# A change to a kernel

A Trainium2 kernel in raw Bass. Each change is traced through the code before it is run; then its result is given, and at the end why.

## The inputs

From the reference program:

~~~python
kernel_name = 'mk_gnn_ffn_d1_gnn_r8_7a2eb6'
~~~

The reference program's inputs, by name, type and shape:

~~~text
x: float32 [1250, 1024]
src: int32 [40000]
dst: int32 [40000]
L0_gnn_W_self0: float32 [1024, 1024]
L0_gnn_W_neigh0: float32 [1024, 1024]
L0_gnn_b0: float32 [1024]
L0_gnn_W_self1: float32 [1024, 1024]
L0_gnn_W_neigh1: float32 [1024, 1024]
L0_gnn_b1: float32 [1024]
L0_ffn_rw1: float32 [1024, 1024]
L0_ffn_rb1: float32 [1024]
L0_ffn_rw2: float32 [1024, 8]
L0_ffn_rb2: float32 [8]
L0_ffn_ew1: float32 [8, 1024, 256]
L0_ffn_eb1: float32 [8, 256]
L0_ffn_ew2: float32 [8, 256, 1024]
L0_ffn_eb2: float32 [8, 1024]
~~~

## The kernel

This version passes the check below. Parts that the changes do not touch are left out, as marked.

~~~python
from contextlib import ExitStack
import concourse.bass as bass
from concourse import mybir
F32 = mybir.dt.float32
F32R = mybir.dt.float32r
BF16 = mybir.dt.bfloat16
F16 = mybir.dt.float16
I32 = mybir.dt.int32
U16 = mybir.dt.uint16
ALU = mybir.AluOpType
ACT = mybir.ActivationFunctionType
AX = mybir.AxisListType
ds = bass.ds
N = 1250
D = 1024
P = 125
NT = N // P
KT = D // 128
E = 40000
NCH = E // P
G = 4
W = 25
NW = N // W
KW = NT * W
SPAN = 1024
EXACT = 4096.0
FAST = NCH // G + NW
ROUNDS = NCH // G
GROUPS = ((0, 4), (4, 4), (8, 2))
COLS = ((0, 418), (418, 416), (834, 416))
NX = 8
HID = 256
TOP = 2
M = 256
# ... lines 35 to 40 stand in the diff
    deepest = max(lag for lag, _ in stages)
    loops = (n - deepest - 1) // 2
    def plain(t):
        for lag, part in stages:
# ... lines 45 to 55 left out
def skewed(e, n, head, tail):
    pipeline(e, n, (0, head), (1, tail))
def build(nc, I, out):
    ctx = ExitStack()
    with ctx:
        prog = {k: [] for k in ("sync", "scalar", "vector", "gpsimd", "tensor")}
        def on(engine):
            return prog[engine].append
        def sem(name):
            return ctx.enter_context(nc.semaphore(name))
        top = nc.sbuf_base + (-nc.sbuf_base) % 32
        R_H, R_A, R_ACC, R_SLAB, R_WORK = (top + x for x in (0, 80000, 130016, 155040, 179616))
        R_CONST = R_WORK + 25344
        class Region:
            def __init__(self, at):
                self.at = at
            def __call__(self, name, shape, dt):
                t = nc.alloc_sbuf_tensor_at(name, shape, dt, offset=self.at)
                size = 2 if dt in (BF16, F16, U16) else 4
                for s in shape[1:]:
                    size *= s
                self.at += size + (-size) % 32
                return t
        C = Region(R_CONST)
        ident = C("ident", [128, 128], F32)
        ones = C("ones", [128, 128], F32)
        bias = C("bias", [128, 3, KT], F32)
# ... lines 83 to 85 left out
        stats = C("stats", [P, 2, 2, 6], F32)
        rstd = C("rstd", [P, 2, 4], F32)
# ... lines 88 to 90 left out
        H = Region(R_H)
        h_hi = H("h_hi", [128, KT, N], F32R)
# ... lines 93 to 95 left out
        S = Region(R_WORK)
# ... lines 97 to 115 left out
        earlier = S("earlier", [NW, NW], F32)
# ... lines 117 to 120 left out
        S = Region(R_ACC + 16384)
        d_rows = S("d_rows", [80, 4, P], I32)
        s_rows = S("s_rows", [80, 4, P], I32)
        d_rowf = S("d_rowf", [80, 4, P], F32)
        s_rowf = S("s_rowf", [80, 4, P], F32)
        S = Region(R_CONST + 3072)
# ... lines 127 to 134 stand in the diff
        w_lo = L("w_lo", [128, 2, KT, 128], F32R)
        L = Region(R_WORK)
        yT = L("yT", [128, N], F32)
        self_part = L("self_part", [128, N], F32)
        dinv_row = L("dinv_row", [128, N], F32)
        y_hi = L("y_hi", [P, NT, 128], F32R)
        y_lo = L("y_lo", [P, NT, 128], F32R)
        L = Region(R_ACC)
# ... lines 143 to 154 stand in the diff
        ids_i = S("ids_i", [128, NS * SUB], I32)
        id_now = S("id_now", [128, 2, SUB], I32)
        slot_now = S("slot_now", [P, 2, TOP], I32)
        sloti = S("sloti", [P, TOP, NT], I32)
        weight = S("weight", [P, TOP, NT], F32)
        step_x = S("step_x", [1, NS], I32)
        taken = S("taken", [P, NX], F32)
        S = Region(R_WORK)
        before = S("before", [P, P], F32)
# ... lines 164 to 169 left out
        less = S("less", [P, NT, NX], F32)
# ... lines 171 to 183 left out
        S = Region(R_H)
        w1_raw = S("w1_raw", [128, 2, KT, HID], F32)
        w1_hi = S("w1_hi", [128, 2, KT, HID], F32R)
        w1_lo = S("w1_lo", [128, 2, KT, HID], F32R)
        w2_raw = S("w2_raw", [128, 2, HK, D], F32)
        w2_hi = S("w2_hi", [128, 2, HK, D], F32R)
        w2_lo = S("w2_lo", [128, 2, HK, D], F32R)
        x_rows = S("x_rows", [128, 2, SUB, D], F32)
        xt_hi = S("xt_hi", [128, 2, KT, M], F32R)
        xt_lo = S("xt_lo", [128, 2, KT, M], F32R)
# ... lines 194 to 203 stand in the diff
        r_rows = S("r_rows", [P, 2, D], F32)
        y_rows = S("y_rows", [P, 2, D], F32)
        ps = ctx.enter_context(nc.psum_tensor("ps", [128, 8, 512], F32))
        o_d = nc.dram_tensor("o_d", (NS * M, D), F32, kind="Internal").ap()
        h1_d = nc.dram_tensor("h1_d", (KT, 128, N), F32, kind="Internal").ap()
        x2_d = nc.dram_tensor("x2_d", (N, D), F32, kind="Internal").ap()
        t_d = nc.dram_tensor("t_d", (N, D), F32, kind="Internal").ap()
        r_d = nc.dram_tensor("r_d", (N, D), F32, kind="Internal").ap()
# ... lines 212 to 216 left out
        def wait_apart(e, sem, value):
            e.wait_ge(sem, value)
            e.sem_inc(s_none, 1)
        @on("gpsimd")
        def _(e):
            e.memset(ident[:], 0.0).then_inc(s_id, 1)
            e.wait_ge(s_id, 1)
            e.affine_select(out=ident[:], in_=ident[:], compare_op=ALU.not_equal, fill=1.0, base=0,
                            pattern=[[-1, 128]], channel_multiplier=1).then_inc(s_id, 1)
            e.memset(ones[:], 1.0).then_inc(s_ones, 1)
            e.memset(epst[:], EPS).then_inc(s_ones, 1)
        @on("sync")
        def _(e):
            e.dma_start(s_rows[:], I["src"].rearrange("(t p n) -> p t n", p=80, n=P)).then_inc(s_small[1], 16)
            for b, name in enumerate(("L0_gnn_b0", "L0_gnn_b1", "L0_ffn_rb1")):
                e.dma_start(bias[:, b, :], I[name].rearrange("(k p) -> p k", p=128),
                            allow_slow_non_contiguous=True).then_inc(s_small[3 + b], 16)
# ... lines 234 to 242 left out
        def _(e):
            e.dma_start(d_rows[:], I["dst"].rearrange("(t p n) -> p t n", p=80, n=P)).then_inc(s_small[0], 16)
            e.dma_start(d_seq[:], I["dst"].rearrange("(p n) -> p n", p=P)).then_inc(s_seq, 16)
            e.wait_ge(s_dn, 1)
            e.dma_start(d_next[0:P - 1, :], I["dst"][1:1 + (P - 1) * NCH].rearrange("(p n) -> p n", p=P - 1)).then_inc(s_next, 16)
            e.dma_start(d_next[P - 1:P, 0:NCH - 1], I["dst"][1 + (P - 1) * NCH:E].rearrange("(p n) -> p n", p=1)).then_inc(s_next, 16)
# ... lines 249 to 329 left out
        def _(e):
            e.wait_ge(s_id, 2)
            e.wait_ge(s_ones, 1)
            def turn(i, rows):
                e.wait_ge(s_ecast, i + 1)
                for t in range(4):
                    mm = e.transpose(ps[0:P, i, 80 * t:80 * t + 80], rows[:, t, :], ident[0:80, 0:80])
# ... lines 337 to 339 left out
            for bank, row in ((2, 0), (3, P - 1)):
                mm = e.matmul(ps[0:NW, bank, 0:NCH], ident[0:P, row:row + 1].to_broadcast([P, NW]), dcol[:],
# ... lines 342 to 350 left out
            for at, t in ((0, past), (256, past_d)):
                mm = e.matmul(ps[0:P, 5, at:at + FAST], ones[0:NW, 0:P], t[:], start=True, stop=True)
# ... lines 353 to 361 left out
        def product(e, bank, u, wait, full):
            for c, (a, w) in enumerate(COLS):
# ... lines 364 to 366 left out
                for k in range(KT):
                    for wt, ht in passes:
                        n += 1
                        mm = e.matmul(ps[:, bank + c, 0:w], wt[:, u, k, :], ht[:, k, a:a + w],
# ... lines 371 to 373 left out
        def first_slabs(tag, w_self, w_neigh, loadable, splittable):
# ... lines 375 to 379 left out
            def _(e):
                loadable(e)
                for u, w in enumerate((w_neigh, w_self)):
                    e.dma_start(w_raw[:, u, :, :], view(w)[:, :, 0:128]).then_inc(w_in[u], 16)
            @on("gpsimd")
            def _(e):
                splittable(e)
                for u in range(2):
                    split_slab(e, u, w_in[u], 16, w_ok[u])
                    rest_slab(e, u, w_ok[u], 1)
# ... lines 390 to 396 stand in the diff
            xr = sem(f"{tag}_xr")
# ... lines 398 to 417 stand in the diff
                return h[:, 4 * g:4 * g + 4, ds(i * P, P)]
            @on("vector")
            def _(e):
                free(e)
# ... lines 422 to 428 stand in the diff
                def low(i, u, q):
                    for g in range(2):
                        e.wait_ge(hi, 2 * i + g + 1)
                        e.tensor_tensor(part_of(h_lo, i, g), bank(u, g), part_of(h_hi, i, g).bitcast(F32),
                                        ALU.subtract).then_inc(lo, 1)
                def inverse(i, u, q):
                    e.wait_ge(sq, i + 1)
                    e.reciprocal(rstd[:, u, 1:2], rstd[:, u, 0:1]).then_inc(st, 1)
                    e.wait_ge(st, 4 * i + 3)
                    e.scalar_tensor_tensor(out=rstd[:, u, 2:3], in0=mv[:, u, 0:1], scalar=-1.0,
                                           in1=rstd[:, u, 1:2], op0=ALU.mult, op1=ALU.mult).then_inc(st, 1)
                pipeline(e, NT, (0, moments), (2, low), (0, inverse))
            @on("scalar")
# ... lines 442 to 450 stand in the diff
                def high(i, u, q):
                    for g in range(2):
                        wait_apart(e, tp, 2 * i + g + 1 + 2)
                        e.activation(part_of(h_hi, i, g), bank(u, g), ACT.Copy).then_inc(hi, 1)
# ... lines 455 to 463 stand in the diff
            def _(e):
                free(e)
                e.sem_inc(tp, 2)
                e.sem_inc(lo, 4)
                def head(i, u, q):
                    e.wait_ge(xr, i + 3)
                    for g in range(2):
                        e.wait_ge(lo, 2 * i + g + 1)
                        for k in range(4):
                            mm = e.transpose(ps[:, 4 + 2 * u + g, k * P:k * P + P],
# ... lines 474 to 480 stand in the diff
        @on("gpsimd")
        def _(e):
            e.memset(adj_f, 0.0).then_inc(s_az, 1)
# ... lines 484 to 489 left out
        class Counts:
            def scalar(e, n, u, c, base):
                wait_apart(e, hot, n + 1)
                e.activation(src_now[:, u, :], scol[:, ds(c, G)], ACT.Copy)
                e.activation(key_now[:, u, :], key[:, ds(c, G)], ACT.Identity, bias=base).then_inc(now, 1)
# ... lines 495 to 506 left out
            def tensor(e, n, u):
                e.wait_ge(hot, n + 3)
                e.wait_ge(out_, n + 1)
                for g in range(G):
                    mm = e.matmul(ps[0:P, u, 0:KW], src_hot[:, u, g, :], key_hot[:, u, g, :], start=(g == 0), stop=(g == G - 1))
                mm.then_inc(prod, 1)
            def gpsimd(e, n, u, j):
                e.wait_ge(out_, n + 3)
                wait_apart(e, took, n + 2)
                cols = adj_f[:, :, ds(j * W, W)]
# ... lines 517 to 563 left out
        for engine in ("scalar", "vector", "gpsimd", "tensor"):
# ... lines 565 to 568 left out
        def sums(e, ones_, adj_):
            for c, (a, w) in enumerate(COLS):
                for k in range(NT):
                    mm = e.matmul(ps[:, 3 + c, 0:w], ones_, adj_[:, k, a:a + w], start=(k == 0), stop=(k == NT - 1))
                mm.then_inc(s_deg, 1)
        @on("tensor")
        def _(e):
            e.wait_ge(s_acc, 1)
            sums(e, ones_r[:], adj)
            e.wait_ge(s_big, 6)
            big = e.value_load(flagi[0:1, 1:2], min_val=0, max_val=1)
            with e.If(big):
                sums(e, ones[0:P, :], adj_f)
            with e.Else():
                e.sem_inc(s_deg, 3)
# ... lines 584 to 599 left out
        def layer(tag, slabs, b, last, free, h_ready, own_ready, meanwhile=None):
# ... lines 601 to 609 left out
            x_in = sem(f"{tag}_xin")
            st = sem(f"{tag}_st")
# ... lines 612 to 616 left out
            def _(e):
                with e.Fori(1, KT) as m:
                    for u, w in enumerate((w_neigh, w_self)):
                        e.wait_ge(w_ok[u], 2 * m)
                        e.dma_start(w_raw[:, u, :, :], view(w)[:, :, ds(m * 128, 128)]).then_inc(w_in[u], 16)
            @on("gpsimd")
            def _(e):
                with e.Fori(1, KT) as m:
                    for u, full, n in ((0, x_full, 3 * m), (1, z_full, 6 * m - 3)):
                        e.wait_ge(full, n)
                        split_slab(e, u, w_in[u], 16 * m + 16, w_ok[u])
                        rest_slab(e, u, w_ok[u], 2 * m + 1)
            @on("tensor")
            def _(e):
# ... lines 631 to 641 left out
                def turn(n0, source, partitions, width):
                    for g, (t, n) in enumerate(GROUPS):
                        e.wait_ge(t_free, n0 + g // 2)
                        for i in range(n):
                            mm = e.transpose(ps[0:P, 6 + g % 2, 128 * i:128 * i + 128],
                                             source[:, P * (t + i):P * (t + i + 1)], ident[:])
                        mm.then_inc(t_full, 1)
                def sums(m, parts, adj_):
                    for c, (a, w) in enumerate(COLS):
                        e.wait_ge(own_out, 3 * m + c + 1)
                        n = 0
                        for k in range(NT):
                            for y in parts:
                                n += 1
                                mm = e.matmul(ps[:, 3 + c, 0:w], y[:, k, :], adj_[:, k, a:a + w],
# ... lines 657 to 686 left out
            def _(e):
# ... lines 688 to 697 left out
                def own(m):
                    for c, (a, w) in enumerate(COLS):
                        e.wait_ge(z_full, 6 * m + c + 1)
                        wait_apart(e, sp_free, 3 * m + c + 1)
                        e.activation(self_part[:, a:a + w], ps[:, 3 + c, 0:w], ACT.Identity,
                                     bias=bias[:, b, ds(m, 1)]).then_inc(own_out, 1)
# ... lines 704 to 708 left out
                def store(m):
                    if not last:
                        e.wait_ge(u_done, 3 * m + 3)
                        e.dma_start(h1_d[ds(m, 1), :, :].rearrange("a p n -> p (a n)"), layer_out[:]).then_inc(st, 16)
                    else:
                        e.wait_ge(x2_ok, 3 * m + 3)
                        e.dma_start(x2_view[:, :, ds(m * 128, 128)], x2_slab[:]).then_inc(st, 16)
# ... lines 716 to 736 left out
            def _(e):
# ... lines 738 to 754 left out
                def residual(m):
                    e.wait_ge(x_in, 16 * m + 16)
                    e.wait_ge(st, 16 * m + 16)
                    for g, (t, n) in enumerate(GROUPS):
                        e.wait_ge(t_full, T * m + 3 + g + 1)
                        e.tensor_tensor(x2_slab[:, t:t + n, :], ps[0:P, 6 + g % 2, 0:128 * n].rearrange("p (k n) -> p k n", k=n),
                                        x_slab[:, t:t + n, :], ALU.add).then_inc(x2_ok, 1)
                        e.wait_ge(x2_ok, 3 * m + g + 1)
                        e.sem_inc(t_free, 1)
# ... lines 764 to 771 left out
                with e.Fori(1, KT - 1) as m:
                    step(m)
                step(KT - 1, final=True)
                if last:
                    residual(KT - 1)
            return dict(st=st, z_full=(z_full, 6 * KT), w_ok=w_ok, u_done=u_done)
# ... lines 778 to 784 stand in the diff
        def relu_low(e, k, source):
            e.wait_ge(h_h, k + 1)
# ... lines 787 to 793 stand in the diff
            for u in range(2):
                e.wait_ge(l0["w_ok"][u], 2 * KT)
# ... lines 796 to 821 stand in the diff
        r_ok = sem("r_ok")
        r_full = sem("r_full")
        rw1_view = I["L0_ffn_rw1"].rearrange("(k p) n -> p k n", p=128)
        @on("sync")
        def _(e):
            e.dma_start(rw2[:], I["L0_ffn_rw2"].rearrange("(k p) n -> p k n", p=128)).then_inc(s_small[2], 16)
            for u in range(2):
                e.wait_ge(l1["w_ok"][u], 2 * KT)
                e.dma_start(w_raw[:, u, :, :], rw1_view[:, :, 128 * u:128 * u + 128]).then_inc(r_in[u], 16)
        @on("gpsimd")
        def _(e):
            e.wait_ge(l1["z_full"][0], 6 * (KT - 1) + 3)
# ... lines 834 to 840 stand in the diff
        def normed(e):
            e.wait_ge(*ln2["lo"])
        @on("sync")
        def _(e):
            with e.Fori(1, KT // 2) as q:
                for u in range(2):
                    e.wait_ge(r_ok, 4 * q + 2 * u - 2)
                    e.dma_start(w_raw[:, u, :, :], rw1_view[:, :, ds(q * 256 + 128 * u, 128)]).then_inc(r_in[u], 16)
        @on("gpsimd")
        def _(e):
            with e.Fori(1, KT // 2) as q:
                for u in range(2):
                    e.wait_ge(r_full, 6 * q + 3 * u)
                    split_slab(e, u, r_in[u], 16 * q + 16, r_ok)
                    rest_slab(e, u, r_ok, 4 * q + 2 * u + 1)
        @on("tensor")
        def _(e):
# ... lines 858 to 864 left out
            def head(m, u, q):
                e.wait_ge(r_ok, 2 * m + 2)
                product(e, 3 * u, u, lambda c: e.wait_ge(r_hid, 3 * m + c + 1), r_full)
            def tail(m, u, q):
                e.wait_ge(r_hid, 3 * m + 3 + 6)
                for i in range(NT):
                    mm = e.matmul(ps[0:P, 6, NX * i:NX * i + NX], hidden[:, u, P * i:P * i + P],
# ... lines 872 to 876 left out
        def _(e):
            e.wait_ge(s_small[5], 16)
            normed(e)
            e.sem_inc(r_log, 2)
            def head(m, u, q):
                e.wait_ge(r_log, m + 1)
                for c, (a, w) in enumerate(COLS):
                    wait_apart(e, r_full, 3 * m + c + 1 + 3)
                    e.activation(hidden[:, u, a:a + w], ps[:, 3 * u + c, 0:w], ACT.Silu, bias=bias[:, 2, ds(m, 1)])\
                        .then_inc(r_hid, 1)
            e.wait_ge(r_zero, 2)
            skewed(e, KT, head, lambda m, u, q: None)
        @on("vector")
        def _(e):
# ... lines 891 to 920 stand in the diff
        g_ex = sem("g_ex")
        g_r = sem("g_r")
        g_cnt = sem("g_cnt")
        g_hot = sem("g_hot")
        g_ids = sem("g_ids")
# ... lines 926 to 936 stand in the diff
            e.memset(before[:], 1.0).then_inc(g_c, 1)
            e.iota(toki[:], [[P, NT]], base=0, channel_multiplier=1).then_inc(g_c, 1)
            e.iota(seqi[:], [[1, 128]], base=0, channel_multiplier=0).then_inc(g_c, 1)
            e.wait_ge(g_c, 4)
            e.affine_select(out=below[:], in_=below[:], compare_op=ALU.is_gt, fill=0.0, base=0,
                            pattern=[[1, NX], [-1, NX]], channel_multiplier=0).then_inc(g_c, 1)
# ... lines 943 to 947 left out
        def _(e):
# ... lines 949 to 959 left out
            e.tensor_tensor(less[:], logit[:], each(peak[:]), ALU.subtract).then_inc(g_ls, 1)
# ... lines 961 to 964 left out
            link(e.tensor_tensor(cmpb[:], cmpb[:],
                                 below[:].rearrange("p (a n) m -> p a n m", a=1).to_broadcast([P, NT, NX, NX]), ALU.mult))
            link(e.tensor_tensor(cmpa[:], cmpa[:], cmpb[:], ALU.max))
            link(e.tensor_reduce(rank[:], cmpa[:], AX.X, ALU.add))
            link(e.tensor_scalar(sel[:], rank[:], float(TOP - 1), None, ALU.is_le))
            e.tensor_reduce(taken[:], sel[:].rearrange("p t n -> p n t"), AX.X, ALU.add).then_inc(g_r, 1)
            e.wait_ge(g_ex, 1)
            link(e.tensor_tensor(less[:], less[:], sel[:], ALU.mult))
# ... lines 973 to 978 stand in the diff
                link(e.tensor_tensor(cum[:, t, :], cum[:, t - 1, :], sel[:, t - 1, :], ALU.add))
            link(e.tensor_scalar(steps[:], ps[0:P, 7, NX:2 * NX], 1.0 / M, 0.5 - 0.5 / M, ALU.mult, ALU.add))
            link(e.tensor_scalar(steps[:], steps[:], ROUND, ROUND, ALU.add, ALU.subtract))
            link(e.memset(first[:], 0.0))
            for x in range(1, NX):
                link(e.tensor_tensor(first[:, x:x + 1], first[:, x - 1:x], steps[:, x - 1:x], ALU.add))
            ids = seqf[0:1, 0:NS].rearrange("p (n a) -> p n a", a=1).to_broadcast([1, NS, NX - 1])
# ... lines 986 to 988 left out
            e.tensor_copy(step_x[:], step_f[:]).then_inc(g_x, 1)
# ... lines 990 to 1005 left out
            for c in range(TOP):
                half = block_hot[:, c * NT:(c + 1) * NT, :]
                e.tensor_tensor(half, half, tokf[:].rearrange("p (n a) -> p n a", a=1).to_broadcast([P, NT, NS * SUB]),
                                ALU.mult).then_inc(g_hot, 1)
            e.wait_ge(g_ids, 1)
            e.tensor_copy(ids_i[:], ps[:, 7, 64:64 + NS * SUB]).then_inc(g_ok, 1)
        @on("scalar")
# ... lines 1013 to 1031 stand in the diff
        m_xin = [[sem(f"m_xin{u}{b}") for b in range(SUB)] for u in range(2)]
        m_tx = sem("m_tx")
        m_xhi = sem("m_xhi")
        m_xlo = sem("m_xlo")
# ... lines 1036 to 1040 left out
        m_out = sem("m_out")
        m_st = [sem(f"m_st{u}") for u in range(2)]
        NB = SUB * 2
        w1_view = I["L0_ffn_ew1"].rearrange("e (k p) h -> e p k h", p=128)
# ... lines 1045 to 1052 stand in the diff
            for w in range(2):
                e.sem_inc(m_wlo[w], 2)
            def head(s, u, q):
                x = e.value_load(step_x[0:1, ds(s, 1)], min_val=0, max_val=NX - 1)
                for w, (raw, view) in enumerate(((w1_raw, w1_view), (w2_raw, w2_view))):
                    e.wait_ge(m_wlo[w], s + 1)
                    e.dma_start(raw[:, u], view[ds(x, 1)].rearrange("a p k n -> p (a k) n")).then_inc(m_win[w][u], 16)
            skewed(e, NS, head, lambda s, u, q: None)
        @on("gpsimd")
        def _(e):
            gated(e)
            e.wait_ge(g_ok, 1)
            e.sem_inc(m_tx, 8)
            def head(s, u, q):
                wait_apart(e, m_tx, 4 * s + 4)
                e.tensor_copy(id_now[:, u, :], ids_i[:, ds(s * SUB, SUB)]).then_inc(m_idx, 1)
                wait_apart(e, m_idx, s + 1)
                for b in range(SUB):
                    e.indirect_dma_start(out=x_rows[:, u, b, :], out_offset=None, in_=t_d[:, :],
                                         in_offset=bass.IndirectOffsetOnAxis(ap=id_now[:, u, b:b + 1], axis=0)).then_inc(m_xin[u][b], 16)
            skewed(e, NS, head, lambda s, u, q: None)
        @on("tensor")
        def _(e):
# ... lines 1076 to 1080 left out
            def turn(s, u, q, groups=range(4)):
# ... lines 1082 to 1084 left out
                for g in groups:
                    e.wait_ge(m_xlo, 4 * s + g + 1)
                    for k in range(2):
                        for b in range(SUB):
                            mm = e.transpose(ps[:, g % 2, k * M + 128 * b:k * M + 128 * b + 128],
                                             x_rows[:, u, b, 128 * (2 * g + k):128 * (2 * g + k + 1)], ident[:])
                    mm.then_inc(m_tx, 1)
            def head(s, u, q):
                e.wait_ge(m_wlo[0], s + 3)
                e.wait_ge(m_xlo, 4 * s + 4 + 2)
                for j in range(HK):
                    e.wait_ge(m_h, HK * s + j + 1)
                    n = 0
                    for k in range(KT):
                        for wt, xt in ((w1_hi, xt_hi), (w1_hi, xt_lo), (w1_lo, xt_hi)):
                            n += 1
                            mm = e.matmul(ps[:, 2 + j, 0:M], wt[:, u, k, 128 * j:128 * j + 128], xt[:, u, k, :],
# ... lines 1102 to 1105 left out
            def tail(s, u, q):
                e.wait_ge(m_hlo, s + 1)
                e.wait_ge(m_wlo[1], s + 3)
                for b in range(SUB):
                    for half in range(2):
                        e.wait_ge(m_out, NB * s + NB + 2 * b + half + 1)
                        n = 0
                        for j in range(HK):
                            for ht, wt in ((hid_hi, w2_hi), (hid_hi, w2_lo), (hid_lo, w2_hi)):
                                n += 1
                                mm = e.matmul(ps[:, 4 + 2 * b + half, :], ht[:, u, j, 128 * b:128 * b + 128],
# ... lines 1117 to 1120 left out
        def more(s):
            return not isinstance(s, int) or s < NS - 1
        group = lambda t, u, g: t[:, u, 2 * g:2 * g + 2, :]
        bank = lambda g: ps[:, g % 2, :].rearrange("p (k n) -> p k n", k=2)
        @on("scalar")
        def _(e):
            gated(e)
            e.wait_ge(g_eb, 16)
            def w1(s, u, q):
                e.wait_ge(m_win[0][u], 16 * q + 16)
                e.wait_ge(m_g1, HK * s + HK)
                e.activation(w1_hi[:, u], w1_raw[:, u], ACT.Copy).then_inc(m_whi[0], 1)
            def w2(s, u, q):
                e.wait_ge(m_win[1][u], 16 * q + 16)
                e.wait_ge(m_g2, NB * s + NB)
                e.activation(w2_hi[:, u], w2_raw[:, u], ACT.Copy).then_inc(m_whi[1], 1)
            def rows(s, u, q, groups=range(4)):
                for g in groups:
# ... lines 1139 to 1146 stand in the diff
                    e.activation(hid[:, u, j, :], ps[:, 2 + j, 0:M], ACT.Silu, bias=eb1c[:, ds(x * HK + j, 1)]).then_inc(m_h, 1)
                    if more(s):
                        rows(s + 1, 1 - u, q + u, range(2 * j, 2 * j + 2))
# ... lines 1150 to 1169 stand in the diff
        @on("vector")
        def _(e):
            gated(e)
            def w(i, raw, hi, lo, s, u, q):
                e.wait_ge(m_whi[i], s + 1)
                e.tensor_tensor(lo[:, u], raw[:, u], hi[:, u].bitcast(F32), ALU.subtract).then_inc(m_wlo[i], 1)
            def rows(s, u, q, groups=range(4)):
                for g in groups:
                    e.wait_ge(m_xhi, 4 * s + g + 1)
# ... lines 1179 to 1199 stand in the diff
        f_idx = sem("f_idx")
# ... lines 1201 to 1206 stand in the diff
        def _(e):
            e.sem_inc(f_y, 2)
            for u in range(2):
                e.sem_inc(f_st[u], 16)
            e.wait_ge(m_g1, HK * NS + 4)
            def head(i, u, q):
                e.wait_ge(f_y, i + 1)
                e.dma_start(r_rows[:, u, :], r_d[ds(i * P, P), :]).then_inc(f_rin[u], 16)
            def tail(i, u, q):
                e.wait_ge(f_y, i + 3)
                e.dma_start(out[ds(i * P, P), :], y_rows[:, u, :]).then_inc(f_st[u], 16)
# ... lines 1218 to 1221 left out
        def _(e):
            for u in range(2):
                e.wait_ge(m_st[u], 16 * ((NS + 1 - u) // 2) + 16)
            def head(i, u, q):
                wait_apart(e, f_y, i + 1)
                e.tensor_copy(slot_now[:, u, :], sloti[:, :, ds(i, 1)].rearrange("p c a -> p (c a)")).then_inc(f_idx, 1)
                wait_apart(e, f_idx, i + 1)
                for c in range(TOP):
                    e.indirect_dma_start(out=pick[:, u, c, :], out_offset=None, in_=o_d[:, :],
                                         in_offset=bass.IndirectOffsetOnAxis(ap=slot_now[:, u, c:c + 1], axis=0)).then_inc(f_oin[c][u], 16)
            skewed(e, NT, head, lambda i, u, q: None)
        @on("vector")
# ... lines 1234 to 1248 stand in the diff
                                  (block.tensor, prog["tensor"])):
                @engine
                def _(e, parts=parts):
                    for part in parts:
                        part(e)
_INS = ["x", "src", "dst", "L0_gnn_W_self0", "L0_gnn_W_neigh0", "L0_gnn_b0", "L0_gnn_W_self1", "L0_gnn_W_neigh1",
# ... lines 1255 to 1270 left out
~~~

## The check

Each version is built for the chip and then run in the instruction-level simulator with its race detector on. The run must end, and the outputs must be finite and agree with the reference within bounds. A version can fail by a data race, a semaphore race, a deadlock, NaN or inf, wrong values, a read of memory that it has not written, or a refusal by the build. The simulator fills memory that was never written with NaN and refuses most reads of bytes that still belong to an earlier tile.

## Change 1, to the kernel above

~~~diff
--- before.py
+++ after.py
@@ -35,6 +35,7 @@
 NS = (TOP * N + NX * (M - 1)) // M
 SUB = M // 128
 HK = HID // 128
+H_IN = 4
 EPS = 1e-5
 ROUND = 1.5 * 2.0 ** 23
 def pipeline(e, n, *stages):
@@ -127,8 +128,8 @@
         tabj = S("tabj", [1, FAST], I32)
         tabc = S("tabc", [1, FAST], I32)
         L = Region(R_ACC)
+        xn = L("xn", [P, 2, D], F32)
         xin = L("xin", [P, 2, D], F32)
-        xn = L("xn", [P, 2, D], F32)
         L = Region(R_SLAB)
         w_raw = L("w_raw", [128, 2, KT, 128], F32)
         w_hi = L("w_hi", [128, 2, KT, 128], F32R)
@@ -143,12 +144,9 @@
         layer_out = L("layer_out", [128, N], F32)
         x_slab = L("x_slab", [P, NT, 128], F32)
         x2_slab = L("x2_slab", [P, NT, 128], F32)
-        h_in = Region(R_ACC + 5024)("h_in", [128, 2, N], F32)
-        L = Region(R_A)
-        hidden = L("hidden", [128, 2, N], F32)
-        x2_rows = L("x2_rows", [P, 2, D], F32)
-        t_rows = L("t_rows", [P, 2, D], F32)
-        sum_rows = L("sum_rows", [P, 2, D], F32)
+        h_in = Region(R_ACC + 5024)("h_in", [128, H_IN, N], F32)
+        x2_all = Region(R_A)("x2_all", [P, NT, D], F32)
+        hidden = Region(R_ACC + 8192)("hidden", [128, 2, N], F32)
         S = Region(R_CONST + 3072)
         rb2b = S("rb2b", [P, NX], F32)
         eb1c = S("eb1c", [128, NX * HK], F32)
@@ -194,10 +192,11 @@
         hid = S("hid", [128, 2, HK, M], F32)
         hid_hi = S("hid_hi", [128, 2, HK, M], F32R)
         hid_lo = S("hid_lo", [128, 2, HK, M], F32R)
+        gate_T = S("gate_T", [NX, N], F32)
+        eb2 = S("eb2", [NX, D], F32)
         assert S.at <= R_WORK
         S = Region(R_WORK)
         o_rows = S("o_rows", [128, 2, SUB, D], F32)
-        b2_row = S("b2_row", [128, 2, D], F32)
         assert S.at <= R_CONST
         S = Region(R_H)
         pick = S("pick", [P, 2, TOP, D], F32)
@@ -390,7 +389,9 @@
             return w_self, w_neigh, x_full, z_full, w_in, w_ok
         nothing = lambda e: None
         slabs0 = first_slabs("l0", I["L0_gnn_W_self0"], I["L0_gnn_W_neigh0"], nothing, nothing)
-        def layer_norm(tag, src, free, t_out=None):
+        def layer_norm(tag, src, free, t_out=None, kept=None):
+            rows = (lambda i, u: kept[:, ds(i, 1), :].rearrange("p a n -> p (a n)")) if kept is not None else \
+                (lambda i, u: xin[:, u, :])
             x_in = [sem(f"{tag}_in{u}") for u in range(2)]
             st = sem(f"{tag}_st")
             sq = sem(f"{tag}_sq")
@@ -398,20 +399,31 @@
             tp = sem(f"{tag}_tp")
             hi = sem(f"{tag}_hi")
             lo = sem(f"{tag}_lo")
-            t_st = [sem(f"{tag}_ts{u}") for u in range(2)] if t_out is not None else []
+            t_st = [sem(f"{tag}_ts{u}") for u in range(2)] if kept is not None else []
+            sm = sem(f"{tag}_sm") if kept is not None else None
             @on("sync")
             def _(e):
                 free(e)
                 e.sem_inc(xr, 2)
-                def load(i, u, q):
-                    e.wait_ge(xr, i + 1)
-                    e.dma_start(xin[:, u, :], src[ds(i * P, P), :]).then_inc(x_in[u], 16)
-                def store(i, u, q):
-                    if t_out is None:
-                        return
+                def load(i, u):
+                    e.dma_start(rows(i, u), src[ds(i * P, P), :]).then_inc(x_in[u], 16)
+                def store(i, u):
                     e.wait_ge(xr, i + 3)
                     e.dma_start(t_out[ds(i * P, P), :], xn[:, u, :]).then_inc(t_st[u], 16)
-                skewed(e, NT, load, store)
+                for u in range(2):
+                    load(u, u)
+                with e.Fori(1, NT // 2) as q:
+                    for u in range(2):
+                        if kept is None:
+                            e.wait_ge(xr, 2 * q + u + 1)
+                        else:
+                            e.wait_ge(st, 8 * q + 4 * u - 7)
+                        load(2 * q + u, u)
+                        if kept is not None:
+                            store(2 * q + u - 2, u)
+                if kept is not None:
+                    for u in range(2):
+                        store(NT - 2 + u, u)
             def bank(u, g):
                 return ps[:, 4 + 2 * u + g, 0:4 * P].rearrange("p (k n) -> p k n", k=4)
             def part_of(h, i, g):
@@ -422,7 +434,7 @@
                 def moments(i, u, q):
                     e.wait_ge(x_in[u], 16 * q + 16)
                     for g in range(2):
-                        mm = e.bn_stats(stats[:, u, g, :], xin[:, u, 512 * g:512 * g + 512])
+                        mm = e.bn_stats(stats[:, u, g, :], rows(i, u)[:, 512 * g:512 * g + 512])
                     mm.then_inc(st, 1)
                     wait_apart(e, st, 4 * i + 1)
                     e.bn_aggr(mv[:, u, :], stats[:, u, :, :].rearrange("p a b -> p (a b)")).then_inc(st, 1)
@@ -442,9 +454,10 @@
             def _(e):
                 e.wait_ge(s_ones, 2)
                 free(e)
-                if t_out is not None:
+                if kept is not None:
                     for u in range(2):
                         e.sem_inc(t_st[u], 16)
+                    e.sem_inc(sm, 2)
                 def deviation(i, u, q):
                     e.wait_ge(st, 4 * i + 2)
                     e.activation(rstd[:, u, 0:1], mv[:, u, 1:2], ACT.Sqrt, bias=epst[0:P, :]).then_inc(sq, 1)
@@ -455,9 +468,10 @@
                 def normal(i, u, q):
                     e.wait_ge(st, 4 * i + 4)
                     e.wait_ge(tp, 2 * i)
-                    if t_out is not None:
+                    if kept is not None:
                         e.wait_ge(t_st[u], 16 * q + 16)
-                    e.activation(xn[:, u, :], xin[:, u, :], ACT.Identity, bias=rstd[:, u, 2:3],
+                        wait_apart(e, sm, i + 1)
+                    e.activation(xn[:, u, :], rows(i, u), ACT.Identity, bias=rstd[:, u, 2:3],
                                  scale=rstd[:, u, 1:2]).then_inc(xr, 1)
                 pipeline(e, NT, (0, deviation), (1, high), (0, normal))
             @on("tensor")
@@ -474,7 +488,14 @@
                                              xn[:, u, 128 * (4 * g + k):128 * (4 * g + k + 1)], ident[0:P, 0:P])
                         mm.then_inc(tp, 1)
                 pipeline(e, NT, (0, head))
-            return dict(lo=(lo, 2 * NT + 4), t_st=t_st)
+            if kept is not None:
+                @on("gpsimd")
+                def _(e):
+                    def add(i, u, q):
+                        e.wait_ge(xr, i + 3)
+                        e.tensor_tensor(rows(i, u), rows(i, u), xn[:, u, :], ALU.add).then_inc(sm, 1)
+                    pipeline(e, NT, (0, add))
+            return dict(lo=(lo, 2 * NT + 4), t_st=t_st, sm=(sm, NT + 2))
         ln0 = layer_norm("ln0", I["x"], lambda e: None)
         s_az = sem("s_az")
         s_acc = sem("s_acc")
@@ -778,7 +799,7 @@
         def turned(e):
             e.wait_ge(ln0["lo"][0], ln0["lo"][1])
             e.wait_ge(s_acc, 1)
-        h_got = [sem(f"h_got{u}") for u in range(2)]
+        h_got = [sem(f"h_got{u}") for u in range(H_IN)]
         h_h = sem("h_h")
         h_l = sem("h_l")
         h_row = lambda t, k: t[:, ds(k, 1), :].rearrange("p a n -> p (a n)")
@@ -787,7 +808,7 @@
             e.scalar_tensor_tensor(out=h_row(h_lo, k), in0=source, scalar=0.0, in1=h_row(h_hi, k).bitcast(F32),
                                    op0=ALU.max, op1=ALU.subtract).then_inc(h_l, 1)
         l0 = layer("l0", slabs0, 0, False, turned, nothing, lambda e: e.wait_ge(s_drow, 6),
-                   lambda e: pipeline(e, KT - 1, (0, lambda k, u, q: relu_low(e, k, h_in[:, u, :]))))
+                   lambda e: [relu_low(e, k, h_in[:, k % H_IN, :]) for k in range(KT - 1)])
         def l0_products(e):
             e.wait_ge(l0["z_full"][0], 6 * (KT - 1) + 3)
         def l0_split(e):
@@ -796,26 +817,24 @@
         slabs1 = first_slabs("l1", I["L0_gnn_W_self1"], I["L0_gnn_W_neigh1"], l0_split, l0_products)
         @on("sync")
         def _(e):
-            e.sem_inc(h_l, 2)
-            def head(k, u, q):
-                e.wait_ge(h_l, k + 1)
-                wait_apart(e, l0["st"], 16 * k + 16)
-                e.dma_start(h_in[:, u, :], h1_d[ds(k, 1), :, :].rearrange("a p n -> p (a n)")).then_inc(h_got[u], 16)
-            pipeline(e, KT - 1, (0, head))
+            for k in range(KT - 1):
+                e.wait_ge(l0["st"], 16 * k + 16)
+                if k >= H_IN:
+                    e.wait_ge(h_l, k - H_IN + 1)
+                e.dma_start(h_in[:, k % H_IN, :], h1_d[k]).then_inc(h_got[k % H_IN], 16)
         @on("scalar")
         def _(e):
             l0_products(e)
-            def head(k, u, q):
-                wait_apart(e, h_got[u], 16 * q + 16)
-                e.activation(h_row(h_hi, k), h_in[:, u, :], ACT.Relu).then_inc(h_h, 1)
-            pipeline(e, KT - 1, (0, head))
+            for k in range(KT - 1):
+                e.wait_ge(h_got[k % H_IN], 16 * (k // H_IN) + 16)
+                e.activation(h_row(h_hi, k), h_in[:, k % H_IN, :], ACT.Relu).then_inc(h_h, 1)
             e.wait_ge(l0["u_done"], 3 * KT)
             e.activation(h_row(h_hi, KT - 1), layer_out[:], ACT.Relu).then_inc(h_h, 1)
         @on("vector")
         def _(e):
             relu_low(e, KT - 1, layer_out[:])
         def relued(e):
-            e.wait_ge(h_l, KT + 2)
+            e.wait_ge(h_l, KT)
         l1 = layer("l1", slabs1, 1, True, lambda e: (e.wait_ge(*l0["z_full"]), e.wait_ge(l0["st"], 16 * (KT - 1))),
                    relued, nothing)
         r_in = [sem(f"r_in{u}") for u in range(2)]
@@ -834,7 +853,7 @@
             for u in range(2):
                 split_slab(e, u, r_in[u], 16, r_ok)
                 rest_slab(e, u, r_ok, 2 * u + 1)
-        ln2 = layer_norm("ln2", x2_d, lambda e: e.wait_ge(l1["st"], 16 * KT + 16), t_d)
+        ln2 = layer_norm("ln2", x2_d, lambda e: e.wait_ge(l1["st"], 16 * KT + 16), t_d, x2_all)
         r_hid = sem("r_hid")
         r_log = sem("r_log")
         r_zero = sem("r_zero")
@@ -891,30 +910,11 @@
             normed(e)
             e.memset(hidden[:, 0, :], 0.0).then_inc(r_zero, 1)
             e.wait_ge(r_log, KT + 2)
-        b_in = [sem(f"b_in{u}") for u in range(2)]
-        b_add = sem("b_add")
-        b_st = [sem(f"b_st{u}") for u in range(2)]
+        b_st = sem("b_st")
         @on("sync")
         def _(e):
-            for u in range(2):
-                e.wait_ge(ln2["t_st"][u], 16 * (NT // 2) + 16)
-                e.sem_inc(b_st[u], 16)
-            e.sem_inc(b_add, 2)
-            def load(i, u, q):
-                e.wait_ge(b_add, i + 1)
-                for t, d in ((x2_rows, x2_d), (t_rows, t_d)):
-                    e.dma_start(t[:, u, :], d[ds(i * P, P), :]).then_inc(b_in[u], 16)
-            def store(i, u, q):
-                e.wait_ge(b_add, i + 3)
-                e.dma_start(r_d[ds(i * P, P), :], sum_rows[:, u, :]).then_inc(b_st[u], 16)
-            skewed(e, NT, load, store)
-        @on("gpsimd")
-        def _(e):
-            def add(i, u, q):
-                wait_apart(e, b_in[u], 32 * q + 32)
-                e.wait_ge(b_st[u], 16 * q + 16)
-                e.tensor_tensor(sum_rows[:, u, :], x2_rows[:, u, :], t_rows[:, u, :], ALU.add).then_inc(b_add, 1)
-            pipeline(e, NT, (0, add))
+            e.wait_ge(*ln2["sm"])
+            e.dma_start(r_d.rearrange("(t p) n -> p t n", p=P), x2_all[:]).then_inc(b_st, 16)
         g_c = sem("g_c")
         g_v = sem("g_v")
         g_ls = sem("g_ls")
@@ -926,11 +926,16 @@
         g_x = sem("g_x")
         g_ok = sem("g_ok")
         g_eb = sem("g_eb")
+        g_w = sem("g_w")
+        g_wT = sem("g_wT")
+        g_b2 = sem("g_b2")
         @on("sync")
         def _(e):
             e.dma_start(rb2b[:], I["L0_ffn_rb2"].partition_broadcast(P)).then_inc(s_rb2, 16)
             e.dma_start(eb1c[:], I["L0_ffn_eb1"].rearrange("e (k p) -> p (e k)", p=128),
                         allow_slow_non_contiguous=True).then_inc(g_eb, 16)
+            e.wait_ge(r_full, 3 * KT + 3)
+            e.dma_start(eb2[:], I["L0_ffn_eb2"]).then_inc(g_b2, 16)
         @on("gpsimd")
         def _(e):
             e.memset(below[:], 1.0).then_inc(g_c, 1)
@@ -973,6 +978,7 @@
             link(e.tensor_reduce(peak[:], less[:], AX.X, ALU.add))
             link(e.reciprocal(peak[:], peak[:]))
             link(e.tensor_tensor(less[:], less[:], each(peak[:]), ALU.mult))
+            e.sem_inc(g_w, 1)
             e.wait_ge(g_cnt, 1)
             link(e.tensor_copy(cum[:, 0, :], ps[0:P, 7, 0:NX]))
             for t in range(1, NT):
@@ -1013,19 +1019,27 @@
         def _(e):
             e.wait_ge(g_ls, 1)
             e.activation(less[:], less[:], ACT.Exp).then_inc(g_ex, 1)
+            for g, (t, n) in enumerate(GROUPS):
+                e.wait_ge(g_wT, g + 1)
+                e.activation(gate_T[:, P * t:P * (t + n)], ps[0:NX, g, 0:P * n], ACT.Copy).then_inc(g_w, 1)
         @on("tensor")
         def _(e):
             e.wait_ge(g_r, 1)
             e.matmul(ps[0:P, 7, 0:NX], before[:], taken[:], start=True, stop=True, skip_group_check=True)
             e.matmul(ps[0:P, 7, NX:2 * NX], ones[0:P, 0:P], taken[:], start=False, stop=True,
                      skip_group_check=True).then_inc(g_cnt, 1)
+            e.wait_ge(g_w, 1)
+            e.wait_ge(r_hid, 3 * KT + 6)
+            for g, (t, n) in enumerate(GROUPS):
+                for i in range(n):
+                    mm = e.transpose(ps[0:NX, g, P * i:P * i + P], less[:, t + i, :], ident[0:P, 0:P])
+                mm.then_inc(g_wT, 1)
             e.wait_ge(g_hot, 2)
             for i in range(TOP * NT):
                 mm = e.matmul(ps[:, 7, 64:64 + NS * SUB], place_hot[:, i, :], block_hot[:, i, :],
                               start=(i == 0), stop=(i == TOP * NT - 1))
             mm.then_inc(g_ids, 1)
         m_win = [[sem(f"m_win{w}{u}") for u in range(2)] for w in range(2)]
-        m_bin = [sem(f"m_bin{u}") for u in range(2)]
         m_whi = [sem(f"m_whi{w}") for w in range(2)]
         m_wlo = [sem(f"m_wlo{w}") for w in range(2)]
         m_idx = sem("m_idx")
@@ -1045,8 +1059,10 @@
         w2_view = I["L0_ffn_ew2"].rearrange("e (k p) n -> e p k n", p=128)
         def gated(e):
             e.wait_ge(g_x, 1)
+            e.wait_ge(b_st, 16)
+            e.wait_ge(g_w, 4)
             for u in range(2):
-                e.wait_ge(b_st[u], 16 * (NT // 2) + 16)
+                e.wait_ge(ln2["t_st"][u], 16 * (NT // 2) + 16)
         @on("sync")
         def _(e):
             gated(e)
@@ -1139,8 +1155,6 @@
                     e.wait_ge(m_tx, 4 * s + g + 1 + 8)
                     e.activation(group(xt_hi, u, g), bank(g), ACT.Copy).then_inc(m_xhi, 1)
             def head(s, u, q):
-                if more(s):
-                    w1(s + 1, 1 - u, q + u)
                 x = e.value_load(step_x[0:1, ds(s, 1)], min_val=0, max_val=NX - 1)
                 for j in range(HK):
                     wait_apart(e, m_g1, HK * s + j + 1 + 4)
@@ -1150,20 +1164,15 @@
                 e.wait_ge(m_h, HK * s + HK + 2)
                 e.wait_ge(m_g2, NB * s + NB)
                 e.activation(hid_hi[:, u], hid[:, u], ACT.Copy).then_inc(m_hhi, 1)
+                if more(s):
+                    w1(s + 1, 1 - u, q + u)
                 w2(s, u, q)
             def tail(s, u, q):
                 e.wait_ge(m_out, NB * s + NB + 2 * NB)
                 e.dma_start(o_d[ds(s * M, M), :].rearrange("(b p) n -> p b n", p=128), o_rows[:, u]).then_inc(m_st[u], 16)
-                if not isinstance(s, int) or s < NS - 2:
-                    bias_row(s + 2, u)
-            def bias_row(s, u):
-                x = e.value_load(step_x[0:1, ds(s, 1)], min_val=0, max_val=NX - 1)
-                e.dma_start(b2_row[:, u, :], I["L0_ffn_eb2"][ds(x, 1), :].to_broadcast([128, D])).then_inc(m_bin[u], 16)
             e.sem_inc(m_out, 2 * NB)
             for u in range(2):
                 e.sem_inc(m_st[u], 16)
-            bias_row(0, 0)
-            bias_row(1, 1)
             w1(0, 0, 0)
             rows(0, 0, 0)
             skewed(e, NS, head, tail)
@@ -1179,21 +1188,19 @@
                     e.tensor_tensor(group(xt_lo, u, g), bank(g), group(xt_hi, u, g).bitcast(F32), ALU.subtract).then_inc(m_xlo, 1)
             def head(s, u, q):
                 if more(s):
-                    w(0, w1_raw, w1_hi, w1_lo, s + 1, 1 - u, q + u)
-                if more(s):
                     rows(s + 1, 1 - u, q + u)
                 e.wait_ge(m_hhi, s + 1)
                 e.tensor_tensor(hid_lo[:, u], hid[:, u], hid_hi[:, u].bitcast(F32), ALU.subtract).then_inc(m_hlo, 1)
+                if more(s):
+                    w(0, w1_raw, w1_hi, w1_lo, s + 1, 1 - u, q + u)
                 w(1, w2_raw, w2_hi, w2_lo, s, u, q)
             def tail(s, u, q):
-                e.wait_ge(m_bin[u], 16 * q + 16)
                 e.wait_ge(m_st[u], 16 * q + 16)
                 for b in range(SUB):
                     for half in range(2):
                         e.wait_ge(m_g2, NB * s + 2 * b + half + 1 + 2 * NB)
                         cols = slice(512 * half, 512 * half + 512)
-                        e.tensor_tensor(o_rows[:, u, b, cols], ps[:, 4 + 2 * b + half, :], b2_row[:, u, cols], ALU.add)\
-                            .then_inc(m_out, 1)
+                        e.tensor_copy(o_rows[:, u, b, cols], ps[:, 4 + 2 * b + half, :]).then_inc(m_out, 1)
             w(0, w1_raw, w1_hi, w1_lo, 0, 0, 0)
             rows(0, 0, 0)
             skewed(e, NS, head, tail)
@@ -1201,6 +1208,8 @@
         f_oin = [[sem(f"f_oin{c}{u}") for u in range(2)] for c in range(TOP)]
         f_rin = [sem(f"f_rin{u}") for u in range(2)]
         f_mix = sem("f_mix")
+        f_bias = sem("f_bias")
+        f_free = sem("f_free")
         f_y = sem("f_y")
         f_st = [sem(f"f_st{u}") for u in range(2)]
         @on("sync")
@@ -1234,15 +1243,31 @@
         def _(e):
             def head(i, u, q):
                 e.wait_ge(f_rin[u], 16 * q + 16)
-                e.wait_ge(f_oin[0][u], 16 * q + 16)
                 e.wait_ge(f_st[u], 16 * q + 16)
-                e.scalar_tensor_tensor(out=y_rows[:, u, :], in0=pick[:, u, 0, :], scalar=weight[:, 0, ds(i, 1)],
-                                       in1=r_rows[:, u, :], op0=ALU.mult, op1=ALU.add).then_inc(f_mix, 1)
-                e.wait_ge(f_mix, i + 1)
-                e.wait_ge(f_oin[1][u], 16 * q + 16)
-                e.scalar_tensor_tensor(out=y_rows[:, u, :], in0=pick[:, u, 1, :], scalar=weight[:, 1, ds(i, 1)],
-                                       in1=y_rows[:, u, :], op0=ALU.mult, op1=ALU.add).then_inc(f_y, 1)
-            skewed(e, NT, head, lambda i, u, q: None)
+                e.wait_ge(f_bias, i + 1)
+                y = y_rows[:, u, :]
+                for half in range(2):
+                    cols = slice(512 * half, 512 * half + 512)
+                    mm = e.tensor_tensor(y[:, cols], ps[0:P, 4 + 2 * u + half, :], r_rows[:, u, cols], ALU.add)
+                mm.then_inc(f_free, 1)
+                for c in range(TOP):
+                    e.wait_ge(f_free, TOP * i + c + 1 + 2)
+                    e.wait_ge(f_oin[c][u], 16 * q + 16)
+                    e.scalar_tensor_tensor(out=y, in0=pick[:, u, c, :], scalar=weight[:, c, ds(i, 1)], in1=y,
+                                           op0=ALU.mult, op1=ALU.add).then_inc((f_free, f_y)[c], 1)
+            pipeline(e, NT, (0, head))
+        @on("tensor")
+        def _(e):
+            e.wait_ge(g_b2, 16)
+            e.wait_ge(m_out, NB * NS + 2 * NB)
+            e.sem_inc(f_free, 2)
+            for i in range(NT):
+                u = i % 2
+                e.wait_ge(f_free, max(TOP * i - 1, 1))
+                for half in range(2):
+                    mm = e.matmul(ps[0:P, 4 + 2 * u + half, :], gate_T[:, P * i:P * i + P], eb2[:, 512 * half:512 * half + 512],
+                                  start=True, stop=True)
+                mm.then_inc(f_bias, 1)
         with nc.Block() as block:
             for engine, parts in ((block.sync, prog["sync"]), (block.scalar, prog["scalar"]),
                                   (block.vector, prog["vector"]), (block.gpsimd, prog["gpsimd"]),
~~~

### Trace

1. Hunks in order.
- `H_IN = 4`; `xn` and `xin` swap places in R_ACC.
- `h_in` grows to four slots. `x2_all` [125,10,1024] goes at R_A, `hidden` at R_ACC+8192. `gate_T` and `eb2` join the R_H overlay; `b2_row` leaves.
- `layer_norm`: option `kept`, new load/store loop, semaphore `sm`, gpsimd `add` in place.
- ReLU stage unrolled over `h_got[4]`; `h_l` loses its head start.
- r_d is one DMA (`b_st`).
- Gate: `g_w`, `g_wT`, `g_b2`; transposes into banks 0..2.
- Expert loop: `w1` split moved later, bias rows removed, `tensor_copy` to `o_rows`.
- Final: bias matmuls into banks 4..7, `f_bias`, `f_free`.

2. Space. `h_in` is 4*5000 = 20000 B from R_ACC+5024, ending at 25024; R_SLAB − R_ACC = 155040 − 130016 = 25024, an exact fit. `x2_all` is 40960 B, 80000..120960, below R_ACC at 130016. `hidden` is 138208..148208, below R_SLAB. R_H overlay: nine 16384 B buffers reach 147456, three `hid` buffers 159744, `gate_T` (5024) 164768, `eb2` 168864; the limit is 179616. All fit.

3. Do the moved buffers hit live bytes? `hidden` covers the old `xin` bytes and part of `x2_slab`, but not `xn` (0..8192 of R_ACC), which is still being stored to `t_d`. With `kept`, `xin` is unused. Its first write follows `normed(e)`, which follows `l1["st"]`. `x2_all` replaces the adjacency bytes only after `e.wait_ge(l1["st"], 16 * KT + 16)`. Slots 2 and 3 of `h_in` reach `d_rows`..`s_rowf` (R_ACC+16384 on); those feed the adjacency, and a slot is written only after `l0["st"]`, which follows layer 0 work gated on `s_acc`. Ordered.

4. ReLU slots. Sync: k=0..3 wait only `st` 16k+16; k=4 waits h_l 1, k=6 waits h_l 3, so slot k%4 has been consumed by `relu_low` k−4, itself after `h_h`. Scalar waits 16 for k=0..3 and 32 for k=4..6. `relued` at KT = 8: seven from `meanwhile` plus one final, with no head start. The counts agree. The `x_slab` load that reuses these bytes is in left-out lines; its extent 5024..10144 already overlapped the earlier `h_in`.

5. ln2 loads. Could two DMAs share x_in[u] unconsumed? Load i waits st 8q+4u−7 = 4(i−2)+1; i=2 gives 1, i=9 gives 29. That is `bn_stats` of i−2, which itself followed its `x_in` wait. For ln0 the wait is xr i+1, with head start 2, meaning `normal` i−2 is done and `xin` free. Stores: i−2 after load i, then 8 and 9 after the loop, each at xr i+3. No load depends on a later store.

6. `sm`. Scalar adds 2; `normal` i waits i+1: i=0 passes, i=2 needs 3, that is add 0 done, so `xn` slot u is free. It also waits `t_st[u]` for the store and `tp` for the transposes. `add` i waits xr i+3, so `normal` i has read the row before it is overwritten. Gpsimd runs the add ahead of the router loop and waits on nothing from it. Both operands are SBUF, no PSUM, and each Q7 core stays in its own partitions. The last count is 12 = NT+2, which the r_d DMA waits for.

7. Removed waits: sync's `t_st` and `b_st[u]`. `gated` now holds `b_st` 16, `g_w` 4 and both `t_st` at 96. So `w2_hi`, `x_rows` and `xt_hi` over `x2_all` and `xn` start after those DMAs landed, and the `t_d` gather follows its stores. A full multiple of 16 is what the Trainium skill's DMA page asks for.

8. Gate path. `less` is normalised under `link`, whose definition is left out. Vector then adds 1 to `g_w`; scalar adds three, total 4. Tensor waits r_hid 3KT+6 = 30, the value the m=7 tail uses, so banks 0..5 have been read. Transposes give [8,125]; groups hold 500, 500, 250 columns, under 512. `gate_T` column order P*t+p matches token order. Could the expert transposes overwrite banks 0/1 before scalar has copied? They need gathered `x_rows`, and gpsimd's `gated` waits g_w 4. Scalar reaches the copies before its own `gated`, so no cycle. Later writes to `less`, if any, would be in left-out lines.

9. `eb2` lies on old `w_hi` bytes, `gate_T` on `w_raw`/`w_hi`. `eb2` waits r_full 3KT+3 = 27, where head start 3 is implied by `3 * m + c + 1 + 3`: all products are done. `gate_T` follows the tensor queue past those products.

10. Expert loop. `w1(s+1)` waits m_g1 2s+4, product s−1, unchanged. Its consumer is tensor head s+1; product s needs only w1(s), split in head s−1 (w1(0) in the prologue). Vector mirrors the order: rows, `hid_lo`, w1, w2. `w2(s)` waits m_g2 4s+4, from tail s−2, which tensor issues before head s. Sync loads w1 of s+1 after `m_wlo[1]` of s−2. No cycle appears. `tensor_copy` still waits `m_st` and `m_g2`; `m_bin` guarded only `b2_row`.

11. Final stage. Tensor waits m_out NB*NS+2NB, so every read of banks 4..7 is over. `f_free` starts at 2. Matmul i=0,1 wait 1; i=2 waits 3 (add 0 gives 3); i=3 waits 5 (2+2+1); i=9 waits 17, and add 7 gives 2+14+1 = 17. Vector waits 2i+3 then 2i+4 before the two mixes; `f_y` counts once per row block. The first half's add precedes the second on a strict FIFO queue, as `bn_stats` pairs do. The bank being written is never the bank being read. `y_rows` waits `f_st[u]`, and `r_rows` reuse waits `f_y`.

12. Values. Sum of w·(o+b) equals sum of w·o plus gate·eb2: `less` is zero off the top two and normalised. r_d = x2 + LN(x2) as before. The fp32 operands have K=8 partitions and 512 columns, one bank.

13. No fault was found. Riskiest is the in-place `x2_all` update with loads at register-held SBUF offsets; `e.wait_ge(xr, i + 3)` and `wait_apart(e, sm, i + 1)` close its order. What remains open is left-out helper code and builder acceptance of those offsets. The forecast is a pass.

Verdict before the run: it passes the check (chance of passing: 82 in 100).

### Result

The version passed the check.

## Why change 1 passed

A near version failed with a data race:

~~~text
PsumBankConflict: PSUM bank conflict (core 0): DVE READ(ps) and the earlier PE WRITE(ps) both use PSUM bank 4, partitions 0-31, and nothing orders them: the earlier instruction is PE instruction #6419 and engine DVE is only synchronized with PE instructions through #6416.
Prior Instruction I-7037 :  PE Matmult wait:S[f_free]>=2 out=[dt.float32@ps_set+2048:[[4096, 125], [1, 512]]] in=[dt.float32@eb2_151_set:[[1024, 8], [1, 512]], dt.float32@gate_T_150_set+250:[[1250, 8], [1, 125]]] start_tensor_calc=True stop_tensor_calc=True tile_size=(32, 128) tile_position=(0, 0) 
[cut]
~~~

From that version to this one:

~~~diff
--- before.py
+++ after.py
@@ -1156,6 +1156,4 @@
                     e.activation(group(xt_hi, u, g), bank(g), ACT.Copy).then_inc(m_xhi, 1)
             def head(s, u, q):
-                if more(s):
-                    w1(s + 1, 1 - u, q + u)
                 x = e.value_load(step_x[0:1, ds(s, 1)], min_val=0, max_val=NX - 1)
                 for j in range(HK):
@@ -1167,4 +1165,6 @@
                 e.wait_ge(m_g2, NB * s + NB)
                 e.activation(hid_hi[:, u], hid[:, u], ACT.Copy).then_inc(m_hhi, 1)
+                if more(s):
+                    w1(s + 1, 1 - u, q + u)
                 w2(s, u, q)
             def tail(s, u, q):
@@ -1189,9 +1189,9 @@
             def head(s, u, q):
                 if more(s):
-                    w(0, w1_raw, w1_hi, w1_lo, s + 1, 1 - u, q + u)
-                if more(s):
                     rows(s + 1, 1 - u, q + u)
                 e.wait_ge(m_hhi, s + 1)
                 e.tensor_tensor(hid_lo[:, u], hid[:, u], hid_hi[:, u].bitcast(F32), ALU.subtract).then_inc(m_hlo, 1)
+                if more(s):
+                    w(0, w1_raw, w1_hi, w1_lo, s + 1, 1 - u, q + u)
                 w(1, w2_raw, w2_hi, w2_lo, s, u, q)
             def tail(s, u, q):
@@ -1264,5 +1264,5 @@
             for i in range(NT):
                 u = i % 2
-                e.wait_ge(f_free, max(TOP * i - TOP, 1))
+                e.wait_ge(f_free, max(TOP * i - 1, 1))
                 for half in range(2):
                     mm = e.matmul(ps[0:P, 4 + 2 * u + half, :], gate_T[:, P * i:P * i + P], eb2[:, 512 * half:512 * half + 512],
~~~

The place most likely to break is the reuse of banks 4 to 7 in the final stage. Block i writes banks `4 + 2 * u + half`, the pair vector read for block i−2. Vector increments `f_free` twice per block: on the second add, and on the c=0 mix through `(f_free, f_y)[c]`. Tensor starts it at 2, so after add i−2 it stands at 2 + 2(i−2) + 1 = 2i−1. The wait `max(TOP * i - 1, 1)` asks for that: 3 for i=2, 5 for i=3, 17 for i=9.

The near version asked for `max(TOP * i - TOP, 1)`. For i=2 that is 2, which `e.sem_inc(f_free, 2)` meets alone; for i=3 it is 4, reached by the c=0 mix of block 0, before add 1.

The message fits: `wait:S[f_free]>=2`, `gate_T_150_set+250` (250 = 2 × 125, so block 2) and `ps_set+2048` (4 × 512, bank 4), against a DVE read, likely block 0's add. The deciding count comes from the code; the PSUM page says two engines on one bank and quadrant raise a collision. The moved `w1` and `w(0, ...)` lines do not touch `f_free`.

On a chip. No chip run of this version is shown, and a pass in the simulator leaves that open.

The trace in hindsight. The forecast was right. Step 11 decided it: "i=2 waits 3 (add 0 gives 3)" and "add 7 gives 2+14+1 = 17" both recount, and exceed the near version's 2 and 16 by one.

Step 3 is false on extent: "the old `xin` bytes and part of `x2_slab`". `hidden` spans R_ACC+8192..18192, so it covers the new `xin` place, the tail of `x_slab` (5024..10144) and all of `x2_slab` (10144..15264). Its ordering through `normed(e)` still holds.

Step 13 names `x2_all` as riskiest, though the bank reuse of step 11 is what the near run broke. Steps 4 and 8 rested partly on left-out lines (`x_slab` load, `link`). The pass settles builder acceptance of the register-held offsets.

To carry over. When a PSUM bank pair is reused every second block under a counter with a head start and several increments per block, add up the value just after the reader's own increment and compare it with the wait; one less lets the writer in early.
